# A change to a kernel

A Trainium2 kernel in raw Bass. Each change is traced through the code before it is run; then its result is given, and at the end why.

## The inputs

From the reference program:

~~~python
kernel_name = 'mk_xattn_ffn_d2_seqx_r8_e82ec3'
~~~

The reference program's inputs, by name, type and shape:

~~~text
x: float32 [32, 128, 128]
ctx_1024: float32 [32, 128, 128]
mask_BxS2_bf1: bool [32, 128]
L0_xattn_Wq: float32 [128, 128]
L0_xattn_bq: float32 [128]
L0_xattn_Wk: float32 [128, 128]
L0_xattn_bk: float32 [128]
L0_xattn_Wv: float32 [128, 128]
L0_xattn_bv: float32 [128]
L0_xattn_Wo: float32 [128, 128]
L0_xattn_bo: float32 [128]
L0_ffn_waff: float32 [8, 128]
L0_ffn_W1: float32 [8, 128, 512]
L0_ffn_b1: float32 [8, 512]
L0_ffn_W2: float32 [8, 512, 128]
L0_ffn_b2: float32 [8, 128]
L0_ffn_affinity_threshold: float32 []
L1_xattn_ln1_s: float32 [128]
L1_xattn_ln1_b: float32 [128]
L1_xattn_lnc_s: float32 [128]
L1_xattn_lnc_b: float32 [128]
L1_xattn_Wq: float32 [128, 1024]
L1_xattn_Wkv: float32 [128, 2048]
L1_xattn_null_kv: float32 [2, 64]
L1_xattn_Wo: float32 [1024, 128]
L1_xattn_lno_s: float32 [128]
L1_xattn_lno_b: float32 [128]
L1_ffn_w_gate: float32 [512, 128]
L1_ffn_w_up: float32 [512, 128]
L1_ffn_w_down: float32 [128, 512]
~~~

## The kernel

This version passes the check below. Parts that the changes do not touch are left out, as marked.

~~~python
from contextlib import ExitStack
import concourse.bass as bass
from concourse import mybir
ALU = mybir.AluOpType
ACT = mybir.ActivationFunctionType
BF16 = mybir.dt.bfloat16
F32 = mybir.dt.float32
I32 = mybir.dt.int32
U32 = mybir.dt.uint32
AX_X = mybir.AxisListType.X
P = 128
EPS_BLOCK = 1e-5
EPS_L1 = 1e-6
def wait(eng, sem, value):
    if isinstance(value, int) and value <= 0:
        return
    eng.wait_ge(sem, value)
# ... lines 18 to 28 left out
    B, E, G = 32, 8, 8
# ... lines 30 to 47 left out
def attention_routing_block(nc, ctx, space, consts, x, ctxT, w, wr, x_res, xn2, stats2, psum, dram):
    B, S, D = x.shape
# ... lines 50 to 75 left out
    bn = sb("l0_bn", [P, 2, 6])
    mv = sb("l0_mv", [P, 2, 2])
    rs = sb("l0_rs", [P, 2, 2])
    bn2 = sb("l0_bn2", [P, 2, 6])
    xb = sb("l0_xb", [P, 2, D])
# ... lines 81 to 89 left out
    on = sb("l0_on", [P, D])
# ... lines 91 to 96 left out
    xb_ready, xn_ready, xT_ready = sem("l0_xb_ready"), sem("l0_xn_ready"), sem("l0_xT_ready")
# ... lines 98 to 116 left out
    def sync_part(sp, after_first_loads):
        def load_x(i):
            a, z = LOADS[i]
            sp.dma_start(x_res[:, a:z, :], x[a:z].rearrange("b p d -> p b d")).then_inc(xc_ld[i] if i else x0_ld, 16)
# ... lines 121 to 151 left out
    def pool_part(g, after_setup, before_loop):
        def x_rsqrt(b, s):
            g.wait_ge(cst, consts["n_ready"])
            g.wait_ge(mv_done, 2 * b + 2)
            nc.gpsimd.tensor_scalar_add(rs[:, s, 0:1], mv[:, s, 1:2], EPS_BLOCK).then_inc(rs_done, 1)
            g.wait_ge(rs_done, 2 * b + 1)
            nc.gpsimd.tensor_tensor(rs[:, s, 1:2], rs[:, s, 0:1], minus_half[:, 0:1], ALU.pow).then_inc(rs_done, 1)
        def x_norm(b, s):
# ... lines 160 to 162 left out
            nc.gpsimd.tensor_scalar(xn[:, s, :], x_res[:, b, :], mv[:, s, 0:1], rs[:, s, 1:2],
                                    ALU.subtract, ALU.mult).then_inc(xn_ready, 1)
        def x_plus(b, s):
# ... lines 166 to 169 left out
            nc.gpsimd.tensor_tensor(xb[:, s, :], x_res[:, b, :], bo_row[:], ALU.add).then_inc(xb_ready, 1)
# ... lines 171 to 185 left out
        def route_norm(r):
            g.wait_ge(x1_stats, 3 * r + 3)
            s = slice(r % 2, r % 2 + 1)
# ... lines 189 to 194 left out
            nc.gpsimd.tensor_scalar(xn2[:, r, :], x_res[:, r, :], stats2[:, r, 0:1], rt["rs2"][:, r:r + 1],
                                    ALU.subtract, ALU.mult).then_inc(rsem["xn2"], 1)
        def denominators(q):
            a, z = GROUPS[q]
            cols, n = slice(a, z), z - a
# ... lines 200 to 259 left out
    def tensor_part(pe, expert_sums_part):
# ... lines 261 to 263 left out
        def x_transpose(b, s):
# ... lines 265 to 267 left out
            elif 2 < b < 6:
# ... lines 269 to 301 left out
        def affinity(r):
# ... lines 303 to 306 left out
            elif r + 4 in close_at:
                pe.wait_ge(rsem["place"], 4 * close_at[r + 4] + 1)
            nc.tensor.matmul(nump[r >= LATE], rt["xnT"][:, r % 2, :], rt["waffT"][:], start=True, stop=True).then_inc(rsem["num_done"], 1)
        def places(q):
# ... lines 311 to 317 left out
            elif z + 5 <= B:
# ... lines 319 to 332 left out
        def max_scores(b, u):
# ... lines 334 to 336 left out
            elif u == 0 and b < 5:
                pe.wait_ge(qz_ready, b + 1)
            wait(pe, mx_ready, 4 * b + 2 * u)
            for j in range(Q4):
                for e in range(2):
                    r = slice(R * (2 * u + e), R * (2 * u + e + 1))
# ... lines 343 to 346 left out
        def scores(b):
# ... lines 348 to 350 left out
            for k in range(Q4):
                r = slice(R * k, R * (k + 1))
# ... lines 353 to 376 left out
        def o_transpose(b, s):
            pe.wait_ge(on_ready, 2 * b + 2)
            nc.tensor.transpose(yp[:, 0:S], on[:], ident[:]).then_inc(outp_done, 1)
# ... lines 380 to 522 left out
    def vector_part(dve):
        def x_stats(b, s):
            x_loaded(dve, b)
            nc.vector.bn_stats(bn[:, s, :], x_res[:, b, :]).then_inc(mv_done, 1)
            dve.wait_ge(mv_done, 2 * b + 1)
            wait(dve, xn_ready, b - 1)
            nc.vector.bn_aggr(mv[:, s, :], bn[:, s, :]).then_inc(mv_done, 1)
        def x_norm(b, s):
            dve.wait_ge(rs_done, 2 * b + 2)
            nc.vector.tensor_scalar(xn[:, s, :], x_res[:, b, :], mv[:, s, 0:1], rs[:, s, 1:2],
                                    ALU.subtract, ALU.mult).then_inc(xn_ready, 1)
# ... lines 534 to 547 left out
        def choose_reciprocal(q):
# ... lines 549 to 551 left out
            nc.vector.reciprocal(rt["tmp"][:, 0:n, :], rt["den"][:, q % 2, 0:n, :]).then_inc(seq, 1)
        def choose_affinity(q):
            a, z = GROUPS[q]
            cols, n, seq, first = slice(a, z), z - a, rsem["choice"], 10 * q
# ... lines 556 to 560 left out
            nc.vector.tensor_reduce(rt["mval"][:, cols], aff, AX_X, ALU.max).then_inc(seq, 1)
        def choose_score(q):
            a, z = GROUPS[q]
            cols, n, seq, first = slice(a, z), z - a, rsem["choice"], 10 * q
# ... lines 565 to 570 left out
        def choose_expert(q):
            a, z = GROUPS[q]
            cols, n, seq, first = slice(a, z), z - a, rsem["choice"], 10 * q
            score, smax, shape = rt["score"][:, 0:n, :], rt["smax"][:, 0:n], [P, z - a, E]
            dve.wait_ge(seq, first + 5)
            nc.vector.tensor_reduce(smax, score, AX_X, ALU.max).then_inc(seq, 1)
            dve.wait_ge(seq, first + 6)
            nc.vector.tensor_tensor(rt["tcrb"][:, cols, :], score, smax.unsqueeze(2).broadcast_to(shape), ALU.is_equal).then_inc(seq, 1)
        def choose_seen(q):
            a, z = GROUPS[q]
            cols, n, seq, first = slice(a, z), z - a, rsem["choice"], 10 * q
# ... lines 582 to 584 left out
            nc.vector.tensor_reduce(rt["gsum"][:], tcr.rearrange("p b e -> p e b"), AX_X, ALU.add).then_inc(seq, 1)
# ... lines 586 to 593 left out
        def choose_spread(q, part):
            if part == 0:
                choose_reciprocal(q)
            elif part == 1:
                choose_affinity(q)
            elif part == 2:
                choose_score(q)
            elif part == 3:
                choose_expert(q)
            elif part == 4:
                choose_seen(q)
        def locate_rows(q):
            a, z = GROUPS[q]
            cols, n, seq, first = slice(a, z), z - a, rsem["place"], 4 * q
# ... lines 608 to 613 left out
        def locate_position(q):
            a, z = GROUPS[q]
            cols, n, seq, first = slice(a, z), z - a, rsem["place"], 4 * q
            dve.wait_ge(seq, first + 2)
            nc.vector.tensor_reduce(rt["posf"][:, cols], rt["place"][:, 0:n, :], AX_X, ALU.add).then_inc(seq, 1)
# ... lines 619 to 623 left out
        def maxima(b, s, k):
# ... lines 625 to 627 left out
            nc.vector.tensor_reduce(mx[:, s, Q4 * k:Q4 * k + Q4], maxp[k % 2].rearrange("p (h t) -> p h t", h=Q4),
                                    AX_X, ALU.max).then_inc(mx_ready, 1)
        def normalise(b, s):
            dve.wait_ge(outp_done, 3 * b + 1)
            o3 = yp.rearrange("p (h c) -> p h c", h=H)
            nc.vector.reciprocal(rden[:], o3[:, :, HD]).then_inc(on_ready, 1)
            dve.wait_ge(on_ready, 2 * b + 1)
            wait(dve, outp_done, 3 * (b - 1) + 2)
            nc.vector.tensor_tensor(on[:].rearrange("p (h d) -> p h d", h=H), o3[:, :, 0:HD],
                                    rden[:].unsqueeze(2).broadcast_to([P, H, HD]), ALU.mult).then_inc(on_ready, 1)
        def residual(b, s):
            dve.wait_ge(outp_done, 3 * b + 3)
            dve.wait_ge(xb_ready, b + 1)
            nc.vector.tensor_tensor(x_res[:, b, :], yp[:, S:2 * S], xb[:, s, :], ALU.add).then_inc(x1_stats, 1)
        def residual_stats(b, s):
            dve.wait_ge(x1_stats, 3 * b + 1)
            nc.vector.bn_stats(bn2[:, s, :], x_res[:, b, :]).then_inc(x1_stats, 1)
            dve.wait_ge(x1_stats, 3 * b + 2)
            nc.vector.bn_aggr(stats2[:, b, :], bn2[:, s, :]).then_inc(x1_stats, 1)
        def route_scale(r):
            dve.wait_ge(rsem["rs2"], 2 * r + 2)
            dve.wait_ge(rsem["xn2"], r)
            nc.vector.tensor_scalar(xn2[:, r, :], x_res[:, r, :], stats2[:, r, 0:1], rt["rs2"][:, r:r + 1],
                                    ALU.subtract, ALU.mult).then_inc(rsem["xn2"], 1)
# ... lines 652 to 663 left out
        for b in range(B):
# ... lines 665 to 699 left out
            elif b >= 1:
# ... lines 701 to 754 left out
def expert_block(nc, ctx, space, consts, w, psum, dram, route, l0, pos_g):
    B, D = 32, P
# ... lines 757 to 762 left out
    XT, YT, WT = 6, 4, 3
# ... lines 764 to 795 left out
    xt, xtT = sb("xt", [P, XT, D]), sb("xtT", [P, 2, D])
# ... lines 797 to 824 left out
    def sync_part(sp):
        def load(i):
            t = sp.value_load(tau[0:1, i:i + 1], min_val=0, max_val=TILES - 1)
            wait(sp, xtt_done, i - XT + 1)
            sp.dma_start(xt[:, i % XT, :], row(xs_tiles, t)).then_inc(xt_in[i % XT], 16)
# ... lines 830 to 882 left out
    def tensor_part(pe, layer1_setup):
# ... lines 884 to 887 left out
        def x_transpose(i):
            pe.wait_ge(xt_in[i % XT], 16 * (i // XT + 1))
            wait(pe, xtT_done, i)
            nc.tensor.transpose(xtp[:, 0:P], xt[:, i % XT, :], ident[:]).then_inc(xtt_done, 1)
# ... lines 892 to 931 left out
        for i in range(NT):
# ... lines 933 to 944 left out
            elif stage == 2:
# ... lines 946 to 984 left out
    def vector_part(dve, layer1_setup):
# ... lines 986 to 988 left out
        def floor(dst, src, whole, above):
# ... lines 990 to 992 left out
            seq.then(nc.vector.tensor_tensor(dst, dst, above, ALU.subtract))
# ... lines 994 to 997 left out
        seq.then(nc.vector.tensor_reduce(last_tile[:], sums[:], AX_X, ALU.add))
        seq.then(nc.vector.tensor_tensor(cmp[:], last_tile[0:1, 0:E - 1].unsqueeze(1).broadcast_to([1, NT, E - 1]),
                                             tile_no[:, 0:NT].unsqueeze(2).broadcast_to([1, NT, E - 1]), ALU.is_le))
        nc.vector.tensor_reduce(eidf[:], cmp[:], AX_X, ALU.add)
        seq.then(nc.vector.tensor_tensor(jump[:], cmp[:], skip[0:1, 0:E - 1].unsqueeze(1).broadcast_to([1, NT, E - 1]), ALU.mult))
        nc.vector.tensor_copy(eid[:], eidf[:])
        seq.then(nc.vector.tensor_reduce(tauf[:], jump[:], AX_X, ALU.add))
# ... lines 1005 to 1012 left out
        seq.then(nc.vector.tensor_reduce(Cc[:], b2_row[:].rearrange("p e d -> p d e"), AX_X, ALU.add))
        nc.vector.tensor_tensor(CD[:], Cc[:].unsqueeze(1).broadcast_to([P, E, D]), Dc[:], ALU.subtract).then_inc(from_dve, 1)
# ... lines 1015 to 1028 left out
        def sorted_rows():
            seq.then(nc.vector.tensor_tensor(shift[:], last_tile[:], nt[:], ALU.subtract))
            seq.then(nc.vector.tensor_scalar(shift[:], shift[:], float(P), float(-ZERO_ROW), ALU.mult, ALU.add))
            seq.then(nc.vector.tensor_tensor(shift[:], shift[:], rt["region"][:], ALU.subtract))
            seq.then(nc.vector.tensor_tensor(rt["num"][:], rt["tcr"][:], shift[:].unsqueeze(1).broadcast_to([P, B, E]), ALU.mult))
            seq.then(nc.vector.tensor_reduce(posz[:], rt["num"][:], AX_X, ALU.add))
            seq.then(nc.vector.tensor_tensor(posz[:], posz[:], rt["posf"][:], ALU.add))
        by_group = rt["aff"][:].rearrange("p (g b) e -> p g (b e)", b=G)
        def affinity_part(k):
            value = rest[:] if k else by_group
            seq.then(nc.vector.tensor_copy(parts[:, :, k, :], value))
            if k < 2:
                seq.then(nc.vector.tensor_tensor(rest[:], value, parts[:, :, k, :], ALU.subtract))
# ... lines 1042 to 1049 left out
        def own_distance(q):
            dve.wait_ge(rank_pe, 2 * q + 2)
            nc.vector.tensor_tensor(dd[:], rank.rearrange("p (b t) -> p b t", b=G),
                                    rt["mval"][:, G * q:G * q + G].unsqueeze(2).broadcast_to([P, G, P]), ALU.subtract).then_inc(cnt_seq, 1)
# ... lines 1054 to 1057 left out
        def count_before(q):
# ... lines 1059 to 1062 left out
            nc.vector.tensor_reduce(cnt[:, q, :], ee[:], AX_X, ALU.add).then_inc(cnt_seq, 1)
# ... lines 1064 to 1070 left out
        for i in range(NT):
            y_out_copy(i)
            if i == 1:
                nc.vector.tensor_reduce(red[:, 0:1], rt["aff"][:].rearrange("p b e -> p (b e)"), AX_X, ALU.add).then_inc(from_dve, 1)
            if i == 3:
                dve.wait_ge(from_pe, ASUM)
                nc.vector.scalar_tensor_tensor(out=red[:, 1:2], in0=rank[:, 0:1], scalar=1.0 / (B * P * E), in1=thr[:],
                                               op0=ALU.mult, op1=ALU.subtract).then_inc(from_dve, 1)
# ... lines 1079 to 1098 left out
            elif stage == 1:
# ... lines 1100 to 1116 left out
def attention_ffn_block(nc, ctx, consts, w, wff, early, x_res, psum, before, gathered, out):
    B, S, D, F = 32, P, P, 512
# ... lines 1119 to 1124 left out
    SN = slice(D, D + H)
    M = 1.5 * 2.0 ** 23
    FLOOR = 1e-5
# ... lines 1128 to 1142 left out
    so_row, bo_row = sb("so_row", [P, D]), sb("bo_row", [P, D])
    mask8, mask_col = sb("mask8", [P, B], mybir.dt.uint8), sb("mask_col", [P, B])
    mrow8, mask_row = sb("mrow8", [P, B, S], mybir.dt.uint8), sb("mask_row", [P, B, S], BF16)
    cin = sb("cin", [P, 2, D])
    wf = fb("wf", [P, 3, F])
    bn = sb("bn", [P, 2, 2, 6])
    mv = sb("mv", [P, 2, 2, 2])
# ... lines 1150 to 1165 left out
    bno, mvo, rso = sb("bno", [P, 6]), sb("mvo", [P, 2]), sb("rso", [P, 2])
    on, on2 = sb("on", [P, D]), sb("on2", [P, D])
    xb = sb("xb", [P, D])
    bn3, ag3 = sb("bn3", [P, 6]), sb("ag3", [P, 2, 2])
# ... lines 1170 to 1172 left out
    vpe, rs3 = fb("vpe", [P, 1]), fb("rs3", [P, 2])
    fxn, am, amc, rc = fb("xn", [P, D]), fb("am", [P, 1]), fb("amc", [P, 2]), fb("rc", [P, 1])
    sgh, cc = fb("sgh", [P, 2]), fb("cc", [P, 2])
    xt, xq, xqT = fb("xt", [P, D]), fb("xq", [P, D], BF16), fb("xqT", [P, S], BF16)
    th, gt, h = fb("th", [P, F]), fb("gt", [P, F]), fb("h", [P, F])
    hm, hmc, hr, hd = fb("hm", [P, 1]), fb("hmc", [P, 2]), fb("hr", [P, 1]), fb("hd", [P, 2])
# ... lines 1179 to 1182 left out
    cin_ld = [sem(f"cin_ld{s}") for s in range(2)]
    x2_ready, x2_stats = sem("x2_ready"), sem("x2_stats")
    pool_rs, rs_ready, xcn_ready = sem("pool_rs"), sem("rs_ready"), sem("xcn_ready")
# ... lines 1186 to 1198 left out
    rso_ready = sem("rso_ready")
    xb_ready, x3_stats = sem("xb_ready"), sem("x3_stats")
    f_in, wsum_done, wsum_all, w_seq = (fsem(n) for n in ("w_in", "wsum_done", "wsum_all", "w_seq"))
    rs3_ready, fx_seq, amc_ready, sg_ready, xq_ready = (
        fsem(n) for n in ("rs3_ready", "x_seq", "amc_ready", "sg_ready", "xq_ready"))
    xqT_ready, gate_done, up_done, th_ready, gt_ready = (fsem(n) for n in ("xqT_ready", "gate_done", "up_done", "th_ready", "gt_ready"))
    h_ready, h_seq, hr_ready, hd_ready, ht_ready, hq_ready = (
        fsem(n) for n in ("h_ready", "h_seq", "hr_ready", "hd_ready", "ht_ready", "hq_ready"))
# ... lines 1207 to 1213 left out
    LAST = B - 3
    gate_bank = {LAST: tp[0], LAST + 1: maxp[1], LAST + 2: tp[0]}
    up_bank = {LAST: tp[1], LAST + 1: maxp[0], LAST + 2: tp[1]}
    xq_bank = {LAST + 1: op[0], LAST + 2: op[1]}
# ... lines 1218 to 1220 left out
    down_of = [pa if f == LAST + 2 else pb for f in range(B)]
# ... lines 1222 to 1233 left out
    def slot_wait(eng, sems, b):
        eng.wait_ge(sems[b % 2], 16 * (b // 2 + 1))
# ... lines 1236 to 1240 left out
    def sync_weights(sp):
# ... lines 1242 to 1244 left out
        sp.dma_start(so_row[:], w["lno_s"].partition_broadcast(P)).then_inc(w_in, 16)
# ... lines 1246 to 1251 left out
        for j in range(2):
            rows = slice(j * HD, (j + 1) * HD)
            sp.dma_start(nk[rows, j:j + 1], w["nk2"][rows, :]).then_inc(w_in, 16)
        for b in range(2):
            sp.dma_start(cin[:, b, :], w["ctx"][b]).then_inc(cin_ld[b], 16)
# ... lines 1257 to 1259 left out
    def sync_part(sp):
        def context(b):
            sp.wait_ge(xcn_ready, b - 1)
            sp.dma_start(cin[:, b % 2, :], w["ctx"][b]).then_inc(cin_ld[b % 2], 16)
# ... lines 1264 to 1296 left out
    def pool_part(g):
# ... lines 1298 to 1303 left out
        def residual(b):
            slot_wait(g, y_in, b)
            nc.gpsimd.tensor_tensor(x_res[:, b, :], x_res[:, b, :], y[:, b, :], ALU.add).then_inc(x2_ready, 1)
        def spread_of_x(b):
            nc.gpsimd.tensor_scalar(rt[:, b % 2, 0:1], mv[:, b % 2, 0, 1:2], 1.0 + EPS_L1, EPS_BLOCK * EPS_L1,
                                    ALU.mult, ALU.add).then_inc(pool_rs, 1)
        def spread_of_context(b):
            nc.gpsimd.tensor_scalar_add(rt[:, b % 2, 1:2], mv[:, b % 2, 1, 1:2], EPS_L1).then_inc(pool_rs, 1)
        def first_rsqrt(b):
            g.wait_ge(x2_stats, 6 + 2 * b)
            spread_of_x(b)
            g.wait_ge(pool_rs, 4 + b)
            nc.gpsimd.tensor_tensor(rs[:, b, 0:1], rt[:, b, 0:1], minus_half[:, 0:1], ALU.pow).then_inc(rs_ready, 1)
        def rsqrt(b):
            s = b % 2
            g.wait_ge(x2_stats, 4 * b + 4)
# ... lines 1320 to 1323 left out
            nc.gpsimd.tensor_tensor(rs[:, s, :], rt[:, s, :], minus_half[:, 0:2], ALU.pow).then_inc(rs_ready, 1)
# ... lines 1325 to 1338 left out
        def null_distance(b):
            g.wait_ge(mx_ready, 2 * b + 2)
            wait(g, pn_ready, b)
            nc.gpsimd.tensor_tensor(dn[:].rearrange("p (h e i) -> p h e i", h=2, e=2), sn[:, b % 2, :].rearrange("p (h e i) -> p h e i", h=2, e=2),
                                    mx[:, b % 2, :, :, 0:Q4], ALU.subtract).then_inc(dn_ready, 1)
        def out_rsqrt(b):
            g.wait_ge(o_stats, 3 * b + 3)
            wait(g, x3_stats, 5 * (b - 1) + 1)
            nc.gpsimd.tensor_scalar_add(rso[:, 0:1], mvo[:, 1:2], EPS_L1).then_inc(rso_ready, 1)
            g.wait_ge(rso_ready, 2 * b + 1)
            nc.gpsimd.tensor_tensor(rso[:, 1:2], rso[:, 0:1], minus_half[:, 0:1], ALU.pow).then_inc(rso_ready, 1)
        def x_plus(b):
            g.wait_ge(x2_ready, b + 1)
            wait(g, x3_stats, 5 * (b - 1) + 3)
            nc.gpsimd.tensor_tensor(xb[:], x_res[:, b, :], bo_row[:], ALU.add).then_inc(xb_ready, 1)
        def block_rsqrt(f):
            g.wait_ge(x3_stats, 5 * f + 5)
            nc.gpsimd.tensor_scalar_add(vpe[:], ag3[:, f % 2, 1:2], EPS_BLOCK).then_inc(rs3_ready, 1)
            g.wait_ge(rs3_ready, 2 * f + 1)
            nc.gpsimd.tensor_tensor(rs3[:, f % 2:f % 2 + 1], vpe[:], minus_half[:, 0:1], ALU.pow).then_inc(rs3_ready, 1)
        def hidden_scales(f):
            s = slice(f % 2, f % 2 + 1)
            g.wait_ge(amc_ready, f + 1)
            if f == 0:
                g.wait_ge(w_seq, 4)
            wait(g, h_ready, f - 1)
            nc.gpsimd.tensor_tensor(sgh[:, s], amc[:, s], wk[:, 0:1], ALU.mult).then_inc(sg_ready, 1)
            nc.gpsimd.tensor_scalar(cc[:, s], amc[:, s], amc[:, s], wk[:, 1:2], ALU.mult, ALU.mult).then_inc(sg_ready, 1)
        def hidden_round(f):
            g.wait_ge(ht_ready, f + 1)
            wait(g, htr_done, f)
            nc.gpsimd.tensor_scalar(hq[:], ht[:], -M, 127.0, ALU.add, ALU.min).then_inc(hq_ready, 1)
        def out_scale(f):
            s = slice(f % 2, f % 2 + 1)
            g.wait_ge(hr_ready, f + 1)
            wait(g, x4_ready, f - 1)
            nc.gpsimd.tensor_tensor(hd[:, s], hmc[:, s], wmean[:, 2:3], ALU.mult).then_inc(hd_ready, 1)
# ... lines 1376 to 1382 left out
        nc.gpsimd.memset(big_m[:], M).then_inc(p_set, 1)
# ... lines 1384 to 1421 left out
        f = LAST
# ... lines 1423 to 1435 left out
    class Setup:
        def prepare(self, dve):
            dve.wait_ge(w_in, N_W)
            for j in range(2):
                rows = slice(j * HD, (j + 1) * HD)
# ... lines 1441 to 1461 left out
            nc.vector.tensor_tensor(sel[:], ident[:, 0:Q4], ident[:, HD:HD + Q4], ALU.add)
        def wait_free(self, pe):
            pe.wait_ge(setup_done, 5)
        def masks(self, dve, part):
            bs = slice(8 * part, 8 * part + 8)
            ins = nc.vector.tensor_copy(mask_row[:, bs, :].rearrange("p b s -> p (b s)"), mrow8[:, bs, :].rearrange("p b s -> p (b s)"))
            if part == 0:
                ins.then_inc(wsum_done, 1)
            if part == 3:
                ins.then_inc(setup_done, 1)
        def context_stats(self, dve):
            for b in range(2):
                slot_wait(dve, cin_ld, b)
                nc.vector.bn_stats(bn[:, b, 1, :], cin[:, b, :]).then_inc(x2_stats, 1)
            for b in range(2):
                dve.wait_ge(x2_stats, b + 1)
                nc.vector.bn_aggr(mv[:, b, 1, :], bn[:, b, 1, :]).then_inc(x2_stats, 1)
        def context_rsqrt(self, g):
            g.wait_ge(x2_stats, 4)
            nc.gpsimd.tensor_scalar_add(rt[:, :, 1], mv[:, :, 1, 1], EPS_L1).then_inc(pool_rs, 2)
            g.wait_ge(pool_rs, 2)
            nc.gpsimd.tensor_tensor(rs[:, :, 1], rt[:, :, 1], minus_half[:, 0:2], ALU.pow).then_inc(pool_rs, 1)
        def null_keys(self, g):
            g.wait_ge(wsum_done, 1)
            for b in range(2):
                nc.gpsimd.tensor_scalar(nkm[:, b, :], mask_row[:, b, :], nk_neg[:], nk_col[:],
                                        ALU.mult, ALU.add).then_inc(nkm_ready, 1)
        def context_norms(self, dve):
            dve.wait_ge(pool_rs, 3)
            for b in range(2):
                nc.vector.tensor_scalar(cn[:, b, :], cin[:, b, :], mv[:, b, 1, 0:1], rs[:, b, 1:2],
                                        ALU.subtract, ALU.mult).then_inc(wsum_done, 1)
        def context_transposes(self, pe, bank_free):
            pe.wait_ge(*bank_free)
            pe.wait_ge(wsum_done, 4)
            for b in range(2):
                last = nc.tensor.transpose(setup_bank[:, b * S:(b + 1) * S], cn[:, b, :], ident[:])
            last.then_inc(wsum_all, 1)
        def context_copy(self, act, b):
            if b == 0:
                act.wait_ge(w_in, N_W)
                act.wait_ge(wsum_all, 1)
            else:
                act.wait_ge(cTm_ready, b)
                act.wait_ge(w_seq, 1)
            nc.scalar.activation(cT[:], setup_bank[:, b * S:(b + 1) * S], ACT.Identity, bias=bc[:], scale=sc_[:]).then_inc(cT_ready, 1)
        def mask_context(self, g, b):
            g.wait_ge(cT_ready, b + 1)
            nc.gpsimd.tensor_tensor(cTm[:, b, :], cT[:], mask_row[:, b, :], ALU.mult).then_inc(cTm_ready, 1)
        def weight_magnitudes(self, dve):
            dve.wait_ge(f_in, 3 * 16)
            for i in range(3):
                last = nc.vector.tensor_reduce(wsum[:, i:i + 1], wf[:, i, :], AX_X, ALU.add, apply_absolute_value=True)
            last.then_inc(wsum_done, 1)
        def weight_sums(self, pe):
            nc.tensor.matmul(setup_bank[:, 2 * S:2 * S + 3], early["ones"], wsum[:, 0:3], start=True, stop=True).then_inc(wsum_all, 1)
        def weight_means(self, dve):
            dve.wait_ge(wsum_all, 2)
            dve.wait_ge(cT_ready, 1)
            nc.vector.tensor_scalar(wmean[:, 0:3], setup_bank[:, 2 * S:2 * S + 3], 1.0 / (D * F), FLOOR, ALU.mult, ALU.max).then_inc(w_seq, 1)
            dve.wait_ge(w_seq, 1)
            nc.vector.reciprocal(wrec[:, 0:3], wmean[:, 0:3]).then_inc(w_seq, 1)
            nc.vector.tensor_scalar(wk[:, 0:1], wmean[:, 0:1], 0.5, None, ALU.mult).then_inc(w_seq, 1)
            dve.wait_ge(w_seq, 3)
            nc.vector.tensor_tensor(wk[:, 1:2], wk[:, 0:1], wmean[:, 1:2], ALU.mult).then_inc(w_seq, 1)
    def tensor_part(pe):
        pe.wait_ge(setup_done, 6)
        def transposes(b):
            if b <= 1:
                pe.wait_ge(xcn_ready, b + 1)
            if b == 1:
                pe.wait_ge(qT_ready, 1)
            elif b >= 2:
                pe.wait_ge(mxf_ready, 4 * (b - 1) + 2)
            last = nc.tensor.transpose(xcp[b][:, 0:S], xn[:, b % 2, :], ident[:])
            if b >= 2:
                last = nc.tensor.transpose(xcp[b][:, S:2 * S], cn[:, b % 2, :], ident[:])
            last.then_inc(tr_done, 1)
        def xq_transpose(f):
            if f < LAST:
                pe.wait_ge(kT_ready, 2 * (f + 3) + 2)
            else:
                pe.wait_ge(xq_ready, f + 1)
            if f > LAST:
                pe.wait_ge(oT_ready, 2 * (B - 1) + f - LAST)
            nc.tensor.transpose(xtp[f], xq[:], identb[:]).then_inc(xqt_done, 1)
        def queries(b, half):
            bank = (pa, pb)[half]
            if half == 0:
                if b == 0:
                    pe.wait_ge(xT_ready, 1)
                elif b == 1:
                    pe.wait_ge(xT_ready, 2)
                elif b == 2:
                    pe.wait_ge(qT_ready, 3)
                elif b >= 3:
                    pe.wait_ge(o_stats, 3 * (b - 3) + 1)
            elif b >= 4:
                pe.wait_ge(gt_ready, b - 3)
            elif b == 3:
                pe.wait_ge(v_ready, 2 * b - 1)
            elif b >= 1:
                pe.wait_ge(sn_ready, b + 1)
            else:
                pe.wait_ge(kT_ready, 2)
            for i in range(4):
                last = nc.tensor.matmul(bank[:, i * S:(i + 1) * S], Wq[:, 4 * half + i, :], xT[:, b % 2, :], start=True, stop=True)
            last.then_inc(q_done, 1)
        def keys(b, half):
            bank = key_bank(b, half)
            if half == 0:
                pe.wait_ge(cTm_ready, b + 1)
                if b == 0:
                    pe.wait_ge(w_seq, 1)
            elif b >= 2:
                pe.wait_ge(qT_ready, 2 * b + 2)
            for i in range(4):
                last = nc.tensor.matmul(bank[:, i * S:(i + 1) * S], Wk[:, 4 * half + i, :], cTm[:, b % 2, :], start=True, stop=True)
            last.then_inc(k_done, 1)
        def null_scores(b):
            if b < 5:
                pe.wait_ge(xT_ready, b + 1)
            if b == 0:
                pe.wait_ge(qT_ready, 2)
            elif b == 1:
                pe.wait_ge(sn_ready, 1)
            elif b == 2:
                pe.wait_ge(qT_ready, 4)
            elif b < 5:
                pe.wait_ge(kT_ready, 2 * b)
            wait(pe, xqT_ready, b - 3)
            nc.tensor.matmul(pb[:, SN], xT[:, b % 2, :], Wn[:], start=True, stop=True).then_inc(sn_done, 1)
        def output(b):
            if b >= B - 2:
                pe.wait_ge(oT_ready, 2 * b + 2)
            if b == B - 1:
                pe.wait_ge(o_stats, 3 * (b - 1) + 1)
            elif b >= 2:
                pe.wait_ge(h_ready, b - 1)
            elif b == 1:
                pe.wait_ge(v_ready, 2 * (b + 1) + 2)
            else:
                pe.wait_ge(qT_ready, 5)
            for p in range(NP):
                nc.tensor.matmul(pa[:, 0:D], oT[:, p, :], Wo[:, p, :], start=(p == 0), stop=False)
            pe.wait_ge(wT_ready, b + 1)
            nc.tensor.matmul(pa[:, 0:D], wT[:, b % 2, :], NO[:], start=False, stop=True).then_inc(out_done, 1)
        def values(b, half):
            bank = value_bank(b, half)
            if b < 2:
                if b == 1 and half == 0:
                    pe.wait_ge(*before[0])
                if b == 1 and half == 1:
                    pe.wait_ge(kT_ready, 1)
            elif half == 0:
                if b + 1 < B:
                    pe.wait_ge(sn_ready, b + 2)
                else:
                    pe.wait_ge(x4_ready, b - 3)
            elif b + 1 < B:
# ... lines 1622 to 1626 left out
        def max_scores(b, half):
# ... lines 1628 to 1630 left out
            elif half == 0 or b < 4:
# ... lines 1632 to 1636 left out
            if half == 1:
# ... lines 1638 to 1640 left out
                elif b == B - 1:
                    pe.wait_ge(mxf_ready, 4 * b + 2)
            for i in range(4):
                for e in range(2):
                    r, p = slice(e * HD, (e + 1) * HD), 4 * half + i
# ... lines 1646 to 1648 left out
        def scores(b, half):
            if b == 0 and half == 0:
                pe.wait_ge(v_ready, 4)
            for i in range(4):
                for e in range(2):
                    r, p = slice(e * HD, (e + 1) * HD), 4 * half + i
# ... lines 1655 to 1658 left out
        def maxima_transpose(b, half):
# ... lines 1660 to 1662 left out
            elif half == 0 and b == 2:
# ... lines 1664 to 1666 left out
        def minus_max(b, half):
# ... lines 1668 to 1670 left out
            for i in range(4):
                for e in range(2):
                    r = slice(e * HD, (e + 1) * HD)
# ... lines 1674 to 1677 left out
        def weighted(b, half):
# ... lines 1679 to 1682 left out
            for i in range(Q4):
                for j in range(Q4):
                    e, part = j // 2, slice(32 * (j % 2), 32 * (j % 2) + 32)
# ... lines 1686 to 1709 left out
        def gate_part(f):
            if f == 0:
                pe.wait_ge(w_seq, 11)
            if f >= LAST - 1:
                pe.wait_ge(xqT_ready, f + 1)
            if f < LAST:
                pe.wait_ge(v_ready, 2 * (f + 3) + 1)
            elif f == LAST:
                pe.wait_ge(exp_ready, 4 * B - 1)
            elif f == LAST + 1:
                pe.wait_ge(row_ready, 2 * B + 1)
            else:
                pe.wait_ge(gt_ready, LAST + 1)
            nc.tensor.matmul(gate_of[f], xqT[:], wq[:, 0, :], start=True, stop=True).then_inc(gate_done, 1)
        def up_part(f):
            if f < LAST:
                pe.wait_ge(v_ready, 2 * (f + 3) + 2)
            elif f == LAST:
                pe.wait_ge(exp_ready, 4 * B)
            elif f == LAST + 1:
                pe.wait_ge(row_ready, 2 * B + 2)
            else:
                pe.wait_ge(h_ready, LAST + 1)
            nc.tensor.matmul(up_of[f], xqT[:], wq[:, 1, :], start=True, stop=True).then_inc(up_done, 1)
        def h_transposes(f):
            pe.wait_ge(hq_ready, f + 1)
            if f == LAST - 1:
                pe.wait_ge(xqT_ready, LAST + 1)
            if f == LAST + 2:
                pe.wait_ge(o_stats, 3 * (B - 1) + 1)
            elif f >= LAST:
# ... lines 1741 to 1744 left out
        def down(f):
            if f < LAST - 1:
# ... lines 1747 to 1765 left out
        for b in range(B):
# ... lines 1767 to 1784 left out
            if f is not None:
# ... lines 1786 to 1794 left out
            if f is not None:
# ... lines 1796 to 1809 left out
            else:
                spread_reciprocals(0)
                spread_reciprocals(1)
                gate_part(LAST)
                up_part(LAST)
            if f is not None:
                h_transposes(f)
        f = LAST
# ... lines 1818 to 1831 left out
    def scalar_part(act):
# ... lines 1833 to 1880 left out
        def gate_tanh(f):
            act.wait_ge(gate_done, f + 1)
            act.wait_ge(sg_ready, 2 * f + 2)
            wait(act, gt_ready, f)
            nc.scalar.activation(th[:], gate_of[f], ACT.Tanh, scale=sgh[:, f % 2:f % 2 + 1]).then_inc(th_ready, 1)
        def h_scale(f):
            act.wait_ge(hr_ready, f + 1)
# ... lines 1888 to 1890 left out
            nc.scalar.activation(ht[:], h[:], ACT.Identity, scale=hr[:], bias=big_m[:]).then_inc(ht_ready, 1)
# ... lines 1892 to 1904 left out
        for b in range(B):
# ... lines 1906 to 1915 left out
            if f is not None:
# ... lines 1917 to 1923 left out
            if f is not None:
# ... lines 1925 to 1930 left out
            if f is not None:
                act.wait_ge(htr_done, f + 1)
            maxima_copy(b + 1, 0)
            if f is not None:
# ... lines 1935 to 1937 left out
        f = LAST
# ... lines 1939 to 1953 left out
    def vector_part(dve):
        def stats(b):
            s = b % 2
            slot_wait(dve, cin_ld, b)
            nc.vector.bn_stats(bn[:, s, 1, :], cin[:, s, :]).then_inc(x2_stats, 1)
            dve.wait_ge(x2_ready, b + 1)
            nc.vector.bn_stats(bn[:, s, 0, :], x_res[:, b, :]).then_inc(x2_stats, 1)
            dve.wait_ge(x2_stats, 4 * b + 2)
            wait(dve, rs_ready, b - 1)
            nc.vector.bn_aggr(mv[:, s, 0, :], bn[:, s, 0, :]).then_inc(x2_stats, 1)
            nc.vector.bn_aggr(mv[:, s, 1, :], bn[:, s, 1, :]).then_inc(x2_stats, 1)
        def first_stats(b):
            dve.wait_ge(x2_ready, b + 1)
            nc.vector.bn_stats(bn[:, b, 0, :], x_res[:, b, :]).then_inc(x2_stats, 1)
            dve.wait_ge(x2_stats, 5 + 2 * b)
            nc.vector.bn_aggr(mv[:, b, 0, :], bn[:, b, 0, :]).then_inc(x2_stats, 1)
        def first_norm(b):
            dve.wait_ge(x2_stats, 6 + 2 * b)
            dve.wait_ge(rs_ready, b + 1)
            nc.vector.tensor_scalar(xn[:, b, :], x_res[:, b, :], mv[:, b, 0, 0:1], rs[:, b, 0:1], ALU.subtract, ALU.mult).then_inc(xcn_ready, 1)
        def norm(b):
            s = b % 2
            dve.wait_ge(x2_stats, 4 * b + 4)
            dve.wait_ge(rs_ready, b + 1)
            dve.wait_ge(tr_done, b - 1)
            nc.vector.tensor_scalar(xn[:, s, :], x_res[:, b, :], mv[:, s, 0, 0:1], rs[:, s, 0:1], ALU.subtract, ALU.mult)
            nc.vector.tensor_scalar(cn[:, s, :], cin[:, s, :], mv[:, s, 1, 0:1], rs[:, s, 1:2],
                                    ALU.subtract, ALU.mult).then_inc(xcn_ready, 1)
        def k_copy(b, half):
            dve.wait_ge(k_done, 2 * b + half + 1)
            dve.wait_ge(nkm_ready, b + 1)
            wait(dve, t_done, 2 * (b - 1))
            nc.vector.tensor_tensor(kT[:, b % 2, 4 * half:4 * half + 4, :], key_bank(b, half).rearrange("p (n k) -> p n k", n=4),
                                    nkm[:, b % 2, :].unsqueeze(1).broadcast_to([P, 4, S]), ALU.add).then_inc(kT_ready, 1)
        def sn_copy(b):
            dve.wait_ge(sn_done, b + 1)
            wait(dve, dn_ready, b - 1)
            nc.vector.tensor_copy(sn[:, b % 2, :], pb[:, SN]).then_inc(sn_ready, 1)
        def maxima(b, half):
            dve.wait_ge(max_done, 2 * b + half + 1)
            nc.vector.tensor_reduce(mxf[:, 8 * half:8 * half + 8].rearrange("p (e h) -> p e h", e=2),
                                    psum[:, 0:2, :].rearrange("p e (h t) -> p e h t", h=Q4), AX_X, ALU.max).then_inc(mxf_ready, 2)
            dve.wait_ge(mxf_ready, 2 * (2 * b + half + 1))
            dve.wait_ge(sn_ready, b + 1)
            if half == 0:
                wait(dve, t_done, 2 * (b - 1))
                wait(dve, dn_ready, b - 1)
            hs = slice(8 * half, 8 * half + 8)
            nc.vector.tensor_tensor(mx[:, b % 2, half, :, 0:Q4], mxf[:, hs].rearrange("p (e i) -> p e i", e=2),
                                    sn[:, b % 2, hs].rearrange("p (e i) -> p e i", e=2), ALU.max).then_inc(mx_ready, 1)
        def inverse(b):
            dve.wait_ge(sums_done, b + 1)
            dve.wait_ge(nullT_ready, b + 1)
            nc.vector.tensor_tensor(denT[:], denP, nullT[:], ALU.add).then_inc(inverse_seq, 1)
            dve.wait_ge(inverse_seq, 2 * b + 1)
            if b >= 1:
                dve.wait_ge(r_stored, 16 * b)
                dve.wait_ge(wT_ready, b)
            nc.vector.reciprocal(rT[:], denT[:]).then_inc(inverse_seq, 1)
        def normalise(b, half):
            dve.wait_ge(pv_done, 2 * b + half + 1)
            if b == B - 1:
                dve.wait_ge(row_ready, 2 * B + half + 1)
            else:
                dve.wait_ge(r_spread[half], 32 * (b + 1))
            wait(dve, out_done, b)
            nc.vector.tensor_tensor(oT[:, 4 * half:4 * half + 4, :].rearrange("p n q -> p (n q)"), op[half], r_all[:, half, :],
                                    ALU.mult).then_inc(oT_ready, 1)
        def out_copy(b):
            dve.wait_ge(out_done, b + 1)
            wait(dve, x3_stats, 5 * (b - 1) + 1)
            nc.vector.tensor_copy(o[:], pa[:, 0:D]).then_inc(o_stats, 1)
            dve.wait_ge(o_stats, 3 * b + 1)
            nc.vector.bn_stats(bno[:], o[:]).then_inc(o_stats, 1)
            dve.wait_ge(o_stats, 3 * b + 2)
            nc.vector.bn_aggr(mvo[:], bno[:]).then_inc(o_stats, 1)
        def out_norm(b):
            dve.wait_ge(rso_ready, 2 * b + 2)
            nc.vector.tensor_scalar(on[:], o[:], mvo[:, 0:1], rso[:, 1:2], ALU.subtract, ALU.mult).then_inc(x3_stats, 1)
            dve.wait_ge(x3_stats, 5 * b + 1)
            nc.vector.tensor_tensor(on2[:], on[:], so_row[:], ALU.mult).then_inc(x3_stats, 1)
            dve.wait_ge(x3_stats, 5 * b + 2)
            dve.wait_ge(xb_ready, b + 1)
            nc.vector.tensor_tensor(x_res[:, b, :], on2[:], xb[:], ALU.add).then_inc(x3_stats, 1)
            dve.wait_ge(x3_stats, 5 * b + 3)
            nc.vector.bn_stats(bn3[:], x_res[:, b, :]).then_inc(x3_stats, 1)
# ... lines 2040 to 2045 stand in the diff
            nc.vector.tensor_scalar(wt[:], wf[:, i, :], wrec[:, i:i + 1], M, ALU.mult, ALU.add).then_inc(w_seq, 1)
            dve.wait_ge(w_seq, n + 1)
            nc.vector.tensor_scalar(wf[:, i, :], wt[:], -M, -1.0, ALU.add, ALU.max).then_inc(w_seq, 1)
            dve.wait_ge(w_seq, n + 2)
            ins = nc.vector.tensor_scalar(wq[:, i, :], wf[:, i, :], 1.0, None, ALU.min)
            if i == 2:
                ins.then_inc(w_seq, 1)
        def quantise_x(f):
            s, n = slice(f % 2, f % 2 + 1), 4 * f
            dve.wait_ge(rs3_ready, 2 * f + 2)
            nc.vector.tensor_scalar(fxn[:], x_res[:, f, :], ag3[:, f % 2, 0:1], rs3[:, s], ALU.subtract, ALU.mult).then_inc(fx_seq, 1)
            dve.wait_ge(fx_seq, n + 1)
            nc.vector.tensor_reduce(am[:], fxn[:], AX_X, ALU.max, apply_absolute_value=True).then_inc(fx_seq, 1)
            dve.wait_ge(fx_seq, n + 2)
            wait(dve, sg_ready, 2 * (f - 1))
            nc.vector.tensor_scalar(amc[:, s], am[:], FLOOR, 1.0 / 127.0, ALU.max, ALU.mult).then_inc(amc_ready, 1)
            dve.wait_ge(amc_ready, f + 1)
# ... lines 2063 to 2071 stand in the diff
            nc.vector.scalar_tensor_tensor(out=gt[:], in0=th[:], scalar=1.0, in1=gate_of[f], op0=ALU.add, op1=ALU.mult).then_inc(gt_ready, 1)
        def multiply(f):
            dve.wait_ge(up_done, f + 1)
            dve.wait_ge(gt_ready, f + 1)
            dve.wait_ge(sg_ready, 2 * f + 2)
            wait(dve, ht_ready, f)
            nc.vector.scalar_tensor_tensor(out=h[:], in0=up_of[f], scalar=cc[:, f % 2:f % 2 + 1], in1=gt[:],
                                           op0=ALU.mult, op1=ALU.mult).then_inc(h_ready, 1)
        def h_range(f):
            s, n = slice(f % 2, f % 2 + 1), 2 * f
            dve.wait_ge(h_ready, f + 1)
            nc.vector.tensor_reduce(hm[:], h[:], AX_X, ALU.max, apply_absolute_value=True).then_inc(h_seq, 1)
            dve.wait_ge(h_seq, n + 1)
            wait(dve, hd_ready, f - 1)
            nc.vector.tensor_scalar(hmc[:, s], hm[:], FLOOR, 1.0 / 127.0, ALU.max, ALU.mult).then_inc(h_seq, 1)
            dve.wait_ge(h_seq, n + 2)
            nc.vector.reciprocal(hr[:], hmc[:, s]).then_inc(hr_ready, 1)
        def h_round(f):
            dve.wait_ge(ht_ready, f + 1)
            wait(dve, htr_done, f)
            nc.vector.tensor_scalar(hq[:], ht[:], -M, 127.0, ALU.add, ALU.min).then_inc(hq_ready, 1)
        def finish(f):
            dve.wait_ge(down_done, f + 1)
            dve.wait_ge(hd_ready, f + 1)
            if f >= 2:
                dve.wait_ge(stored[f % 2], 16 * (f // 2))
            nc.vector.scalar_tensor_tensor(out=x4[:, f % 2, :], in0=down_of[f][:, 0:D], scalar=hd[:, f % 2:f % 2 + 1],
                                           in1=x_res[:, f, :], op0=ALU.mult, op1=ALU.add).then_inc(x4_ready, 1)
        for b in range(2):
            k_copy(b, 0)
            k_copy(b, 1)
        first_stats(0)
        first_norm(0)
        first_stats(1)
        first_norm(1)
        sn_copy(0)
        maxima(0, 0)
        for b in range(B):
            more = b + 1 < B
            f = b - 3 if b >= 3 else None
            if b >= 2:
                out_copy(b - 2)
            maxima(b, 1)
            if b >= 4:
# ... lines 2116 to 2127 stand in the diff
                norm(b + 2)
            if b >= 1:
                normalise(b - 1, 0)
                normalise(b - 1, 1)
            if more:
# ... lines 2133 to 2143 stand in the diff
        f = LAST
        out_copy(f + 1)
        normalise(B - 1, 0)
        normalise(B - 1, 1)
        out_norm(f + 1)
        finish(f - 1)
        gate_multiply(f)
# ... lines 2151 to 2159 stand in the diff
        gate_multiply(f + 2)
        multiply(f + 2)
        h_range(f + 2)
        finish(f)
        h_round(f + 2)
        finish(f + 1)
        finish(f + 2)
    return dict(sync_early=sync_early, sync_weights=sync_weights, sync=sync_part, pool_setup=pool_setup, gpsimd=pool_part, tensor=tensor_part,
                setup=Setup(),
                scalar=scalar_part, vector=vector_part)
def two_layers(nc, d, out):
    B = 32
    tiles = 264
    dram = dict(xs=nc.dram_tensor("sorted_x", (tiles * P, P), F32, kind="Internal").ap(),
                ys=nc.dram_tensor("sorted_y", (40 * P, P), F32, kind="Internal").ap())
    with ExitStack() as ctx:
        def sb(name, shape, dt=F32):
            return ctx.enter_context(nc.sbuf_tensor(name, shape, dt))
        x_res = sb("x_res", [P, B, P])
        stats2 = sb("stats2", [P, B, 2])
        xy = sb("xy", [P, B, P])
        pos_g = sb("pos_g", [P, B], I32)
        psum = ctx.enter_context(nc.psum_tensor("psum", [P, 8, 512], F32))
        y_in = [ctx.enter_context(nc.semaphore(f"y_in{s}")) for s in range(2)]
        consts = make_consts(nc, ctx)
        early = {n: sb("a_" + n, [P, 8, P]) for n in ("Wq", "Wk", "WqT", "Wo")}
        early["nk"], early["nv_blocks"] = sb("a_nk", [P, 2]), sb("a_nv_blocks", [P, 8 * P])
        early.update({n: sb("a_" + n, [P, 4]) for n in ("wsum", "wmean", "wrec", "wk")})
        early["mx"], early["sel"] = sb("a_mx", [P, 2, 2, 2, 64], BF16), sb("a_sel", [P, 4], BF16)
        with ExitStack() as layer0:
            l0 = attention_routing_block(nc, ctx, layer0, consts, d["x"], d["ctxT"],
                                         {n: d["L0_" + n] for n in ("Wq", "Wk", "Wv", "Wo", "bq", "bk", "bv", "bo")},
                                         dict(waffT=d["E_waffT"]), x_res, xy, stats2, psum, dram)
            route = l0["route"]
            early["ones"] = route[0]["ones"][:]
            ex = expert_block(nc, ctx, layer0, consts,
                              {n: d["E_" + n] for n in ("W1b", "W2", "b1T", "b2", "thr", "tile_no")},
                              psum, dram, route, l0, pos_g)
        af = attention_ffn_block(nc, ctx, consts,
                                 {n[2:]: t for n, t in d.items() if n.startswith("A_")} | dict(ctx=d["ctx"]),
                                 {n: d["F_" + n] for n in ("gateT", "upT", "downT")}, early,
                                 x_res, psum, ex["done"],
                                 dict(y=xy, sems=y_in, pos_g=pos_g, src=dram["ys"], ready=ex["done"]), out)
        block = ctx.enter_context(nc.Block())
        @block.sync
        def _(sp):
            l0["sync"](sp, lambda: ex["sync_weights"](sp))
            sp.wait_ge(*l0["half_done"])
            af["sync_early"](sp)
            sp.wait_ge(*l0["done"])
            af["sync_weights"](sp)
            ex["sync"](sp)
            for q in ex["done"]:
                sp.wait_ge(*q)
            af["sync"](sp)
        @block.gpsimd
        def _(g):
            consts["pool_part"](g)
            l0["gpsimd"](g, lambda: ex["pool_setup"](g), lambda: af["pool_setup"](g))
            ex["gpsimd"](g, af["setup"])
            af["gpsimd"](g)
        @block.tensor
        def _(pe):
            l0["tensor"](pe, lambda first, end: ex["sums"](pe, first, end))
            ex["tensor"](pe, af["setup"])
            af["tensor"](pe)
        @block.scalar
        def _(act):
            l0["scalar"](act, lambda: ex["scalar_setup"](act))
            ex["scalar"](act, af["setup"])
            af["scalar"](act)
        @block.vector
        def _(dve):
            l0["vector"](dve)
            ex["vector"](dve, af["setup"])
            af["vector"](dve)
def kernel(x, ctx_1024, mask_BxS2_bf1, L0_xattn_Wq, L0_xattn_bq, L0_xattn_Wk, L0_xattn_bk, L0_xattn_Wv, L0_xattn_bv,
# ... lines 2237 to 2247 left out
    B, S, D = x.shape
# ... lines 2249 to 2275 left out
~~~

## The check

Each version is built for the chip and then run in the instruction-level simulator with its race detector on. The run must end, and the outputs must be finite and agree with the reference within bounds. A version can fail by a data race, a semaphore race, a deadlock, NaN or inf, wrong values, a read of memory that it has not written, or a refusal by the build. The simulator fills memory that was never written with NaN and refuses most reads of bytes that still belong to an earlier tile.

## Change 1, to the kernel above

~~~diff
--- before.py
+++ after.py
@@ -2040,6 +2040,29 @@
             dve.wait_ge(x3_stats, 5 * b + 4)
             wait(dve, xq_ready, b - 1)
             nc.vector.bn_aggr(ag3[:, b % 2, :], bn3[:]).then_inc(x3_stats, 1)
+        def stats_and_out_norm(b, r):
+            s = b % 2
+            slot_wait(dve, cin_ld, b)
+            nc.vector.bn_stats(bn[:, s, 1, :], cin[:, s, :]).then_inc(x2_stats, 1)
+            dve.wait_ge(rso_ready, 2 * r + 2)
+            nc.vector.tensor_scalar(on[:], o[:], mvo[:, 0:1], rso[:, 1:2], ALU.subtract, ALU.mult).then_inc(x3_stats, 1)
+            dve.wait_ge(x2_ready, b + 1)
+            nc.vector.bn_stats(bn[:, s, 0, :], x_res[:, b, :]).then_inc(x2_stats, 1)
+            dve.wait_ge(x3_stats, 5 * r + 1)
+            nc.vector.tensor_tensor(on2[:], on[:], so_row[:], ALU.mult).then_inc(x3_stats, 1)
+            dve.wait_ge(x2_stats, 4 * b + 2)
+            wait(dve, rs_ready, b - 1)
+            nc.vector.bn_aggr(mv[:, s, 1, :], bn[:, s, 1, :]).then_inc(x2_stats, 1)
+            dve.wait_ge(x3_stats, 5 * r + 2)
+            dve.wait_ge(xb_ready, r + 1)
+            nc.vector.tensor_tensor(x_res[:, r, :], on2[:], xb[:], ALU.add).then_inc(x3_stats, 1)
+            nc.vector.bn_aggr(mv[:, s, 0, :], bn[:, s, 0, :]).then_inc(x2_stats, 1)
+            dve.wait_ge(x3_stats, 5 * r + 3)
+            nc.vector.bn_stats(bn3[:], x_res[:, r, :]).then_inc(x3_stats, 1)
+        def out_aggregate(r):
+            dve.wait_ge(x3_stats, 5 * r + 4)
+            wait(dve, xq_ready, r - 1)
+            nc.vector.bn_aggr(ag3[:, r % 2, :], bn3[:]).then_inc(x3_stats, 1)
         def weight_signs(i):
             n = 4 + 2 * i
             dve.wait_ge(w_seq, n)
@@ -2063,9 +2086,31 @@
             nc.vector.reciprocal(rc[:], amc[:, s]).then_inc(fx_seq, 1)
             dve.wait_ge(fx_seq, n + 3)
             nc.vector.tensor_scalar(xt[:], fxn[:], rc[:], M, ALU.mult, ALU.add).then_inc(fx_seq, 1)
-            dve.wait_ge(fx_seq, n + 4)
+        def round_x(f):
+            dve.wait_ge(fx_seq, 4 * f + 4)
             wait(dve, xqT_ready, f)
             nc.vector.tensor_scalar(xq[:], xt[:], -M, 127.0, ALU.add, ALU.min).then_inc(xq_ready, 1)
+        def range_and_quantise(r, f):
+            s, n = slice(f % 2, f % 2 + 1), 4 * f
+            t, m = slice(r % 2, r % 2 + 1), 2 * r
+            dve.wait_ge(rs3_ready, 2 * f + 2)
+            nc.vector.tensor_scalar(fxn[:], x_res[:, f, :], ag3[:, f % 2, 0:1], rs3[:, s], ALU.subtract, ALU.mult).then_inc(fx_seq, 1)
+            dve.wait_ge(h_ready, r + 1)
+            nc.vector.tensor_reduce(hm[:], h[:], AX_X, ALU.max, apply_absolute_value=True).then_inc(h_seq, 1)
+            dve.wait_ge(fx_seq, n + 1)
+            nc.vector.tensor_reduce(am[:], fxn[:], AX_X, ALU.max, apply_absolute_value=True).then_inc(fx_seq, 1)
+            dve.wait_ge(h_seq, m + 1)
+            wait(dve, hd_ready, r - 1)
+            nc.vector.tensor_scalar(hmc[:, t], hm[:], FLOOR, 1.0 / 127.0, ALU.max, ALU.mult).then_inc(h_seq, 1)
+            dve.wait_ge(fx_seq, n + 2)
+            wait(dve, sg_ready, 2 * (f - 1))
+            nc.vector.tensor_scalar(amc[:, s], am[:], FLOOR, 1.0 / 127.0, ALU.max, ALU.mult).then_inc(amc_ready, 1)
+            dve.wait_ge(h_seq, m + 2)
+            nc.vector.reciprocal(hr[:], hmc[:, t]).then_inc(hr_ready, 1)
+            dve.wait_ge(amc_ready, f + 1)
+            nc.vector.reciprocal(rc[:], amc[:, s]).then_inc(fx_seq, 1)
+            dve.wait_ge(fx_seq, n + 3)
+            nc.vector.tensor_scalar(xt[:], fxn[:], rc[:], M, ALU.mult, ALU.add).then_inc(fx_seq, 1)
         def gate_multiply(f):
             dve.wait_ge(th_ready, f + 1)
             wait(dve, h_ready, f)
@@ -2116,12 +2161,16 @@
                 finish(b - 4)
             if more:
                 sn_copy(b + 1)
-            if b + 2 < B:
+            if b >= 2 and b + 2 < B:
+                stats_and_out_norm(b + 2, b - 2)
+            elif b + 2 < B:
                 stats(b + 2)
-            if b >= 2:
+            else:
                 out_norm(b - 2)
             if b >= 1 and more:
                 k_copy(b + 1, 0)
+            if b >= 2 and b + 2 < B:
+                out_aggregate(b - 2)
             if f is not None:
                 gate_multiply(f)
             if b + 2 < B:
@@ -2133,11 +2182,14 @@
                 maxima(b + 1, 0)
             if f is not None:
                 multiply(f)
-                h_range(f)
-            if b >= 2:
+                range_and_quantise(f, b - 2)
+            elif b >= 2:
                 quantise_x(b - 2)
+                round_x(b - 2)
             if b >= 1 and more:
                 k_copy(b + 1, 1)
+            if f is not None:
+                round_x(b - 2)
             inverse(b)
             if b < 3:
                 weight_signs(b)
@@ -2151,9 +2203,11 @@
         out_copy(f + 2)
         multiply(f)
         quantise_x(f + 1)
+        round_x(f + 1)
         out_norm(f + 2)
         h_range(f)
         quantise_x(f + 2)
+        round_x(f + 2)
         gate_multiply(f + 1)
         multiply(f + 1)
         h_range(f + 1)
~~~

### Trace

1. The hunks, in the diff's order.
   - Hunk 1 adds `stats_and_out_norm(b, r)` and `out_aggregate(r)`. They touch `bn`, `mv`, `on`, `on2`, `x_res`, `bn3`, `ag3`, and semaphores `x2_stats`, `x3_stats`, with waits on `cin_ld`, `rso_ready`, `x2_ready`, `rs_ready`, `xb_ready`, `xq_ready`.
   - Hunk 2 splits `quantise_x` into a part ending at `xt` and `round_x`, which writes `xq` and raises `xq_ready`. It adds `range_and_quantise(r, f)`, interleaving `fxn`, `am`, `amc`, `rc`, `xt` with `hm`, `hmc`, `hr`.
   - Hunk 3 calls the merged stats for 2 <= b < 30 and puts `out_aggregate(b - 2)` behind `k_copy(b + 1, 0)`.
   - Hunk 4 calls `range_and_quantise(f, b - 2)` for b >= 3 and puts `round_x(b - 2)` behind `k_copy(b + 1, 1)`. At b = 2 `round_x(0)` stays directly behind `quantise_x(0)`.
   - Hunk 5 adds `round_x` directly after the two tail `quantise_x` calls.

2. Counts of `x2_stats`. `context_stats` gives 4 and the two `first_stats` give 4, so 8 stand before b = 2. The merged routine adds two bn_stats, reaching 10 = 4*2 + 2, the value in `dve.wait_ge(x2_stats, 4 * b + 2)`. Two aggregates then reach 12, the value `rsqrt(2)` waits for with `4 * b + 4`. At b = 17 the numbers are 68, 70, 72; at the last merged trip, b = 31, they are 124, 126, 128. The aggregates of slots 1 and 0 swap order, but the printed Pool reader waits for the full 4, so the swap closes.

3. Does an aggregate overwrite `mv` while Pool still reads it? `wait(dve, rs_ready, b - 1)` stands before both aggregates and covers `rsqrt(b - 2)`, the last Pool reader of that parity. The VectorE reader of the slot, `norm(b - 2)`, was issued earlier on the same queue than this row's two bn_stats, and `dve.wait_ge(x2_stats, 4 * b + 2)`, which counts them, stands before both aggregates and so covers it. The write after that read closes.

4. Counts of `x3_stats`. For r = 0 the increments are `on` 1, `on2` 2, `x_res` 3, `bn3` 4, and `out_aggregate` 5. The waits `5 * r + 1`, `+ 2`, `+ 3`, `+ 4` each follow their producers. For r = 13 they run 66 to 70; for r = 27, 136 to 140. `block_rsqrt` waits for `5 * f + 5`, which still means the aggregate. `ag3` is protected by `xq_ready` at r - 1, raised when xq(r - 2) has been written and so after its `fxn` read of `ag3`. At b = 4, r = 2, `xq_ready` 1 comes from `round_x(0)` in trip 2. At b = 5 the needed 2 comes from `round_x(1)` in trip 3. This closes.

5. Can the new order stop on a cycle? The x bn_stats and its aggregates now sit behind `rso_ready` 2r + 2 and `xb_ready` r + 1, and the x3 aggregate sits behind `k_copy(b + 1, 0)`. Whether Pool issues `out_rsqrt(b - 2)` before `rsqrt(b + 2)` depends on its loop, and those lines are left out. The printed prerequisites of `out_rsqrt` are `o_stats` 3r + 3 from `out_copy(b - 2)` at the top of the trip, so nothing printed forms a cycle. The question stays without a finding.

6. Counts in `range_and_quantise`, first trip b = 3: r = 0, f = 1, n = 4, m = 0. `fx_seq` stands at 4 from f = 0. `fxn` makes 5 = n + 1, `am` 6 = n + 2, `rc` 7 = n + 3, `xt` 8, which is `4 * f + 4` in `round_x(1)`. `h_seq` goes 1 and 2, matching m + 1 and m + 2. At b = 31, r = 28, f = 29: `fx_seq` goes 117 to 120 and `h_seq` 57, 58. The scale slots are t = r % 2 for `hmc` and s = f % 2 for `amc`, with the former `hd_ready` and `sg_ready` waits. These close. The operands are the old ones, in SBUF with the same dtypes, so legality does not change.

7. Who reads `xq`, and what tells that reader it is written? The reader is TensorE in `xq_transpose(f)`:
   `if f < LAST: pe.wait_ge(kT_ready, 2 * (f + 3) + 2)`, otherwise `pe.wait_ge(xq_ready, f + 1)`, then `nc.tensor.transpose(xtp[f], xq[:], identb[:])`.
   For f < 29 the only wait in this fully printed function is on `kT_ready`, raised by `k_copy`. `kT_ready` goes up 2 per b, so 2(f + 3) + 2 is the increment of `k_copy(f + 3, 1)`.
   In the old loop, trip b = f + 2 issued `quantise_x(b - 2)`, including the write of `xq`, before `k_copy(b + 1, 1)`. That k copy therefore stood behind the xq write on VectorE's in-order queue, and its count vouched for `xq`.

8. The new order, by hand.
   - b = 2, f = 0: `round_x(0)` precedes `k_copy(3, 1)`, which raises `kT_ready` to 8. `xq_transpose(0)` waits for 8. Still covered.
   - b = 3, f = 1: VectorE issues `range_and_quantise(0, 1)`, then `k_copy(4, 1)` raising `kT_ready` to 10, and only then `round_x(1)`. `xq_transpose(1)` waits for 2*4 + 2 = 10. The count is met by an instruction issued before the write of `xq`.
   - b = 16, f = 14: `k_copy(17, 1)` gives 36 = 2*17 + 2, and `round_x(14)` follows it.
   - b = 30, f = 28: `k_copy(31, 1)` gives 64, and `round_x(28)` follows it.
   - f = 29 takes the `xq_ready` branch and is covered.

9. Does something else order the pair? In the other direction, `round_x(1)` waits `xqT_ready` 1, which covers only the transpose of f = 0. Between `round_x(1)` and `xq_transpose(1)` no printed wait connects the write to the read. `gate_part` waits `xqT_ready` only for f >= 28, and that is a later use. The body of TensorE's main loop is left out, but the wait inside the function is the printed one that carried this order, and its meaning is gone. The engines run independently except through semaphores, as the Trainium skill's overview states. So the transpose may read `xq` of f = 0, or bytes under rewriting.

10. The tail: `quantise_x(30)` then `round_x(30)`, and `quantise_x(31)` then `round_x(31)`, pair with waits on `xq_ready` 31 and 32, which count one per row. These close.

11. Weighing. Buffer slots and stage counts hold. The Pool order in step 5 is unseen and gives no printed fault. The lost order between VectorE's `xq` write and TensorE's `xq` read starts at f = 1 and recurs through f = 28. Stale values would follow from the same fault, but the race detector meets the unordered accesses first. The forecast is a data race on `xq`.

Verdict before the run: it fails with a data race (chance of passing: 5 in 100).

### Result

The version failed with a data race.

~~~text
RaceCondition: Single-core race (core 0)
READ(f_xq) without proper synchronization with prior op WRITE(f_xq) which is DVE instruction #763, but this READ is only synchronized with DVE instructions through #762.
Prior Instruction I-18738 : DVE TensorScalarPtr wait:S[f_xqT_ready]>=1 out=[dt.bfloat16@f_xq_set:[[128, 128], [1, 128]]] in=[dt.float32@f_xt_set:[[128, 128], [1, 128]], -12582912, 127] op0=AluOpType.add reverse0=False op1=AluOpType.min reverse1=False apply_transpose=False is_tensor_scalar_addr=False is_scalar_tensor_tensor=False is_tensor_tensor_scan=False negate_second_output=False  update:S[f_xq_ready]++1
Current Instruction I-8635 :  PE Matmult wait:S[a_kT_ready]>=10 out=[dt.bfloat16@psum_set+7936:[[8192, 128], [1, 128]]] in=[dt.bfloat16@identb_set:[[128, 128], [1, 128]], dt.bfloat16@f_xq_set:[[128, 128], [1, 128]]] start_tensor_calc=True stop_tensor_calc=True is_transpose=True tile_size=(128, 128) tile_position=(0, 0)  update:S[a_xqt_done]++1
~~~

## Trying a fix

Steps 7 to 9 found it: the PE read is `xq_transpose(1)` behind `kT_ready` 10, DVE #763 is `round_x(1)`, and the wait vouches only through #762. A repair must count the `f_xq` write itself; `kT_ready` must stay, likely for the bank.

~~~diff
--- before.py
+++ after.py
@@ -1541,6 +1541,5 @@
             if f < LAST:
                 pe.wait_ge(kT_ready, 2 * (f + 3) + 2)
-            else:
-                pe.wait_ge(xq_ready, f + 1)
+            pe.wait_ge(xq_ready, f + 1)
             if f > LAST:
                 pe.wait_ge(oT_ready, 2 * (B - 1) + f - LAST)
~~~

`xq_ready` reaches `f + 1` only when row f of `xq` is written, so every transpose follows its write. The next increment waits for `xqT_ready` of this row, after the transpose, so the count cannot race. `round_x(f)` directly follows the k copy already awaited and needs only the previous row, so no new cycle shows. A second order lost to the regrouping, in left-out lines or the tail, remains the smaller risk. Chance of passing: 86 in 100.

The patched version passed the check.

The run confirms the cause for `xq`; the patched version was not run on a chip. The patch cures the fault and keeps the whole regrouping. "`kT_ready` must stay, likely for the bank" guessed at the bank's left-out lines, and only row 0 can need that wait: in later rows the `xq` write follows the copy. "must count the `f_xq` write itself" is too strict: the count of a VectorE compute instruction issued behind the write would cover it too. The claim that `xqT_ready` comes after the transpose rests on left-out lines; the run reported no race there. "directly follows the k copy already awaited" fails for row 0, where `round_x(0)` comes first. "needs only the previous row" omits `fx_seq` at `4 * f + 4`.

## Why change 1 failed

A wait for a count that a compute instruction raises covers the VectorE compute instructions up to that one, and nothing issued behind it; the message shows this here, with the write as #763 and the read synchronized only through #762. Before the change, the `xq` write of row f preceded `k_copy(f + 3, 1)` on the in-order queue, so the copy's count protected it. For rows 1 to 28 the write now follows that copy, and the count no longer covers it.

A chip could be harmed too: the Trainium skill's overview says engines synchronize only through semaphores, so the transpose can read old or half-written `xq`. Not run on a chip.

The trace in hindsight. Steps 7 and 8 decided it, and they hold.

Step 2 is false where it says the merged routine takes `x2_stats` from 8 to 10. Rows 2 and 3 still go through `stats`, and the merged routine first runs for row 4, from 16 to 18 and then 20. The counts for 17 and 31 hold, but those are rows: row 31 is handled in trip b = 29.

Step 5 is false in two places. It says "The x bn_stats and its aggregates now sit behind" both `rso_ready` and `xb_ready`; only the slot-0 aggregate follows this row's `xb_ready` wait. It names "the printed prerequisites of `out_rsqrt`" as `o_stats` alone; `x3_stats` at `5 * (b - 1) + 1` is also printed.

Steps 5 and 9 rested partly on left-out loops. The patched version settles step 5's doubt about a stop in the simulator, and the message settles step 9's about another wait. No second fault showed.

To carry over. When a read or write is moved on an in-order engine queue behind an instruction that raises a semaphore, look for conflicting accesses on other engines that relied on that instruction's count, and recount which instruction now meets their threshold.
